# A change to a kernel

A Trainium2 kernel in Tile for eight cores. Each change is traced through the code before it is run; then its result is given, and at the end why.

## The inputs

From the reference program:

~~~python
kernel_name = 'mk_cond_seq_d2_seqx_r4_2e5cb8'
~~~

The reference program's inputs, by name, type and shape, before any split over the cores:

~~~text
x: bfloat16 [2, 1024, 256]
cond_2048: bfloat16 [2, 512]
mask_BxS_ff1: bfloat16 [2, 1024]
mask_BxSx1_fk1: bfloat16 [2, 1024, 1]
L0_cond_norm_w: bfloat16 [256]
L0_cond_norm_b: bfloat16 [256]
L0_cond_q_w: bfloat16 [256, 256]
L0_cond_q_b: bfloat16 [256]
L0_cond_k_w: bfloat16 [256, 256]
L0_cond_k_b: bfloat16 [256]
L0_cond_v_w: bfloat16 [256, 256]
L0_cond_v_b: bfloat16 [256]
L0_cond_emb_w: bfloat16 [512, 512]
L0_cond_emb_b: bfloat16 [512]
L0_cond_sb_norm_w: bfloat16 [256]
L0_cond_sb_norm_b: bfloat16 [256]
L0_cond_out_w: bfloat16 [256, 256]
L0_cond_out_b: bfloat16 [256]
L1_cond_ln_w: bfloat16 [256]
L1_cond_ln_b: bfloat16 [256]
L1_cond_Wq: bfloat16 [256, 256]
L1_cond_bq: bfloat16 [256]
L1_cond_Wk: bfloat16 [256, 256]
L1_cond_bk: bfloat16 [256]
L1_cond_Wv: bfloat16 [256, 256]
L1_cond_bv: bfloat16 [256]
L1_cond_W_emb: bfloat16 [512, 512]
L1_cond_b_emb: bfloat16 [512]
L1_cond_ln2_w: bfloat16 [256]
L1_cond_ln2_b: bfloat16 [256]
L1_cond_W_out: bfloat16 [256, 256]
L1_cond_b_out: bfloat16 [256]
~~~

## The kernel

This version passes the check below.

~~~python
import ml_dtypes
import numpy as np
from concourse import bass, mybir
from concourse.kernels.custom_comms.operand import DstId, remote_transfer
from concourse.libnrt import PhysicalAddress, get_dma_mask_from_physical, logical_to_physical_core_id
AF = mybir.ActivationFunctionType
OP = mybir.AluOpType
AX = mybir.AxisListType
ET = mybir.EngineType
F32 = mybir.dt.float32
I32 = mybir.dt.int32
BF = mybir.dt.bfloat16
EPS = 1e-5
SHIFT = 24.0
GROUPS = [list(range(8))]
def input_shard_spec():
    return {
        "x": ("core_a", None, None),
        "cond_2048": ("core_a", None),
        "mask_BxS_ff1": ("core_a", None),
        "mask_BxSx1_fk1": ("core_a", None, None),
    }
def chip_of(arm):
    rank = arm.logical % 8
    phys = lambda r: logical_to_physical_core_id(arm.logical - rank + r, arm.node_id_4, trn_type="TRN2")
    assert phys(rank) == int(arm) % 128 and all(phys(r) // 8 == phys(rank) // 8 for r in range(8))
    return rank, phys(rank), phys
def run(*gens):
    res = [None] * len(gens)
    live = list(range(len(gens)))
    while live:
        for i in list(live):
            try:
                next(gens[i])
            except StopIteration as e:
                res[i] = e.value
                live.remove(i)
    return res
def stagger(first, second):
    order = [0, 1, 0, 0, 1, 0, 1, 0, 0, 0, 0, 0, 0, 0]
    gens, res = [first, second], [None, None]
    for i in order + [0, 1, 1, 1] * 40:
        try:
            if gens[i] is not None:
                next(gens[i])
        except StopIteration as e:
            res[i], gens[i] = e.value, None
    return res
def kernel(tc, ins, outs):
    nc = tc.nc
    x, out = ins["x"], outs[0]
    pid_sp = nc.sync.partition_id()
    ctab = np.zeros((128, 134), np.float32)
    ctab[:, 0:128] = np.eye(128)
    for p in range(128):
        ctab[p, 128 + (p // 16) % 2] = 1.0
        ctab[p, 130 + p // 32] = 1.0
    const_dram = nc.inline_tensor(ctab.astype(ml_dtypes.bfloat16), name="ctab")
    with (
        tc.sbuf_pool(name="w", bufs=1) as wp,
        tc.sbuf_pool(name="a", bufs=2) as ap,
        tc.psum_pool(name="pss", bufs=2) as pss,
        tc.psum_pool(name="psa", bufs=2) as psa,
        tc.psum_pool(name="psm", bufs=2) as psm,
        tc.manual_schedule(engines={ET.PE, ET.Activation, ET.DVE, ET.SP, ET.Pool}),
    ):
        def bank(name, dt=F32):
            return psm.tile([128, 512] if dt == F32 else [128, 1024], dt, name=name, tag="m")
        def abank(name, dt=F32):
            return psa.tile([128, 512] if dt == F32 else [128, 1024], dt, name=name, tag="acc")
        def sbank(name, dt=F32):
            return pss.tile([128, 1024] if dt == F32 else [128, 2048], dt, name=name, tag="s")
        wq = wp.tile([128, 2, 256], BF, name="wq")
        wk = wp.tile([128, 2, 256], BF, name="wk")
        wv = wp.tile([128, 2, 256], BF, name="wv")
        ct = wp.tile([128, 134], BF, name="ct")
        pcv = lambda w: w.rearrange("(c p) n -> p c n", p=128)
        nc.gpsimd.dma_start(out=wq[:], in_=pcv(ins["L0_cond_q_w"][:, :]))
        nc.gpsimd.dma_start(out=wk[:], in_=pcv(ins["L0_cond_k_w"][:, :]))
        nc.gpsimd.dma_start(out=wv[:], in_=pcv(ins["L0_cond_v_w"][:, :]))
        ident, par, ind = ct[:, 0:128], ct[:, 128:130], ct[:, 130:134]
        xq = [wp.tile([128, 2, 256], BF, name=f"xq{i}") for i in range(4)]
        def xload(i):
            nc.sync.dma_start(out=xq[i][:], in_=x[0, bass.ds(((pid_sp + i) & 3) * 256, 256), :].rearrange("(t p) d -> p t d", p=128))
        xload(0)
        rows1 = wp.tile([6, 128], BF, name="rows1")
        nc.scalar.dma_start(out=ct[:], in_=const_dram[:, :])
        for i, k in enumerate(["L0_cond_norm_w", "L0_cond_norm_b", "L0_cond_q_b"]):
            nc.scalar.dma_start(out=rows1[2 * i:2 * i + 2, :], in_=ins[k][:].rearrange("(c p) -> c p", p=128))
        rowsm = wp.tile([8, 128], BF, name="rowsm")
        for i in range(4):
            o = ((pid_sp + i) & 3) * 256
            nc.sync.dma_start(out=rowsm[2 * i:2 * i + 2, :], in_=ins["mask_BxS_ff1"][0, bass.ds(o, 256)].rearrange("(t p) -> t p", p=128))
        xload(1)
        def brow(name):
            t = wp.tile([128, 256], BF, name="b_" + name)
            nc.sync.dma_start(out=t[:], in_=ins[name][:].partition_broadcast(128))
            return t
        vb = brow("L0_cond_v_b")
        xload(2)
        xload(3)
        rows2 = wp.tile([26, 128], BF, name="rows2")
        r = 0
        rix = {}
        for k, ap_ in [("cond", ins["cond_2048"][0])] + [(k, ins[k][:]) for k in [
                "L0_cond_emb_b", "L0_cond_sb_norm_w", "L0_cond_sb_norm_b",
                "L1_cond_ln_w", "L1_cond_ln_b", "L1_cond_bq", "L1_cond_b_emb", "L1_cond_ln2_w", "L1_cond_ln2_b"]]:
            n = ap_.shape[0] // 128
            nc.sync.dma_start(out=rows2[r:r + n, :], in_=ap_.rearrange("(c p) -> c p", p=128))
            rix[k] = r
            r += n
        m1row = wp.tile([2, 128], BF, name="m1row")
        nc.sync.dma_start(out=m1row[:], in_=ins["mask_BxSx1_fk1"][0, bass.ds((pid_sp & 3) * 256, 256), 0].rearrange("(t p) -> t p", p=128))
        def wload(name, nk):
            t = wp.tile([128, nk, ins[name].shape[1]], BF, name="w_" + name)
            nc.sync.dma_start(out=t[:], in_=pcv(ins[name][:, :]))
            return t
        we0 = wload("L0_cond_emb_w", 4)
        wo0 = wload("L0_cond_out_w", 2)
        ob0 = brow("L0_cond_out_b")
        we1 = wload("L1_cond_W_emb", 4)
        wk1 = wload("L1_cond_Wk", 2)
        wv1 = wload("L1_cond_Wv", 2)
        wq1 = wload("L1_cond_Wq", 2)
        bv1 = brow("L1_cond_bv")
        wo1 = wload("L1_cond_W_out", 2)
        bo1 = brow("L1_cond_b_out")
        zt = wp.tile([128, 512], BF, name="zt")
        nc.vector.memset(zt[:], 0.0)
        act0 = wp.tile([1, 1], F32, name="act0")
        nc.vector.memset(act0[:], 0.0)
        nc.scalar.activation(act0[:], act0[:], AF.Exp)
        vt = wp.tile([128, 8, 16, 17], BF, name="vt")
        v1 = wp.tile([128, 2, 8, 33], BF, name="v1")
        nc.gpsimd.memset(v1[:, :, :, 32:33], 1.0)
        def g_rstd(src, name):
            s6 = ap.tile([128, 6], F32, name="s6_" + name, tag="s6", bufs=4)
            mv = ap.tile([128, 2], F32, name="mv_" + name, tag="mv", bufs=8)
            ve = ap.tile([128, 1], F32, name="ve_" + name, tag="ve", bufs=4)
            hv = ap.tile([128, 1], F32, name="hv_" + name, tag="hv", bufs=4)
            yi = ap.tile([128, 1], I32, name="yi_" + name, tag="yi", bufs=4)
            nc.vector.bn_stats(s6[:], src)
            yield
            nc.vector.bn_aggr(mv[:], s6[:])
            yield
            nc.vector.tensor_scalar(ve[:], mv[:, 1:2], EPS, None, OP.add)
            yield
            nc.vector.tensor_scalar(hv[:], mv[:, 1:2], EPS, -0.5, OP.add, OP.mult)
            nc.vector.tensor_scalar(yi[:], ve[:].bitcast(I32), -0.5, float(0x5F3759DF), OP.mult, OP.add)
            yield
            y = yi[:].bitcast(F32)
            for it in range(2):
                a = ap.tile([128, 1], F32, name=f"na{it}_" + name, tag="na", bufs=4)
                y2 = ap.tile([128, 1], F32, name=f"ny{it}_" + name, tag=f"ny{it}", bufs=8)
                nc.vector.scalar_tensor_tensor(a[:], y, hv[:], y, OP.mult, OP.mult)
                yield
                nc.vector.scalar_tensor_tensor(y2[:], a[:], 1.5, y, OP.add, OP.mult)
                yield
                y = y2[:]
            return mv[:, 0:1], y
        def g_norm(src, name):
            mean, rs = yield from g_rstd(src, name)
            xh = ap.tile([128, 256], BF, name="xh_" + name, tag="xh", bufs=6)
            nc.vector.tensor_scalar(xh[:], src, mean, rs, OP.subtract, OP.mult)
            yield
            return xh
        def g_bn(srcs, name):
            T = len(srcs)
            mv = wp.tile([128, T, 2], F32, name="mvb_" + name)
            s6s = []
            for t in range(T):
                s6 = ap.tile([128, 6], F32, name=f"s6b_{name}{t}", tag="s6b", bufs=4)
                nc.vector.bn_stats(s6[:], srcs[t])
                s6s.append(s6)
                yield
            for t in range(T):
                nc.vector.bn_aggr(mv[:, t, :], s6s[t][:])
                yield
            return mv
        def pool_rstd(mv, T, name):
            sm = lambda n, dt=F32: wp.tile([128, T], dt, name=f"{n}_{name}")
            ve, hv, yi, a, nm = sm("bve"), sm("bhv"), sm("byi", I32), sm("ba"), sm("bnm")
            g = nc.gpsimd
            g.tensor_scalar(ve[:], mv[:, :, 1], EPS, None, OP.add)
            g.tensor_scalar(hv[:], mv[:, :, 1], EPS, -0.5, OP.add, OP.mult)
            g.tensor_scalar(yi[:], ve[:].bitcast(I32), -0.5, float(0x5F3759DF), OP.mult, OP.add)
            y = yi[:].bitcast(F32)
            for it in range(2):
                y2 = sm(f"by{it}")
                g.tensor_tensor(a[:], y, y, OP.mult)
                g.tensor_tensor(a[:], a[:], hv[:], OP.mult)
                g.tensor_scalar(a[:], a[:], 1.5, None, OP.add)
                g.tensor_tensor(y2[:], a[:], y, OP.mult)
                y = y2[:]
            return y
        def warm(n, name, cols=512):
            w = sbank("warm" + name)
            for _ in range(n):
                nc.tensor.matmul(w[:, 0:cols], lhsT=zt[:, 0:128], rhs=zt[:, 0:cols], start=True, stop=True)
        nw = lambda c: c1[:, c:c + 1]
        nb = lambda c: c1[:, 2 + c:3 + c]
        qb = lambda c: c1[:, 4 + c:5 + c]
        qp = wp.tile([128, 2, 2, 8, 128], BF, name="qp")
        nc.vector.memset(qp[:, 0], 0.0)
        nc.gpsimd.memset(qp[:, 1], 0.0)
        kT = wp.tile([128, 2, 8, 128], BF, name="kT")
        parb = par.unsqueeze(2).to_broadcast([128, 2, 128])
        warm(6, "0")
        c1 = wp.tile([128, 6], F32, name="c1")
        pt = bank("pt_r1", BF)
        nc.tensor.transpose(pt[:, 0:6], rows1[:], ident[0:6, 0:6])
        warm(5, "1")
        mcol = wp.tile([128, 8], F32, name="mcol")
        kw = wp.tile([128, 8], F32, name="kw")
        vbm = wp.tile([128, 8, 256], BF, name="vbm")
        xTo = [[wp.tile([128, 128], BF, name=f"xTo{t}{c}") for c in range(2)] for t in range(2)]
        def v_evac(m, pv):
            nc.vector.scalar_tensor_tensor(vt[:, m, :, 0:16], pv.rearrange("p (h d) -> p h d", h=16), mcol[:, m:m + 1], vbm[:, m, :].rearrange("p (h d) -> p h d", h=16), OP.mult, OP.add)
        def own_tp(t, xh, alloc, act):
            tp = [alloc(f"tpo{t}{c}", BF) for c in range(2)]
            for c in range(2):
                nc.tensor.transpose(tp[c][:, 0:128], xh[:, c * 128:c * 128 + 128], ident)
            if act:
                nc.scalar.activation(xTo[t][0][:], tp[0][:, 0:128], AF.Identity, bias=nb(0), scale=nw(0))
            else:
                nc.vector.tensor_scalar(xTo[t][0][:], tp[0][:, 0:128], nw(0), nb(0), OP.mult, OP.add)
            nc.scalar.activation(xTo[t][1][:], tp[1][:, 0:128], AF.Identity, bias=nb(1), scale=nw(1))
        def own_mm(t, c, w, p):
            for k in range(2):
                nc.tensor.matmul(p[:, 0:128], lhsT=w[:, k, c * 128:c * 128 + 128], rhs=xTo[t][k][:], start=k == 0, stop=k == 1)
        def own_qmm(t, c, alloc):
            pq = alloc(f"pqo{t}{c}")
            own_mm(t, c, wq, pq)
            return pq
        def own_qev(t, c, pq, split):
            q2 = ap.tile([128, 2, 128], BF, name=f"q2{t}{c}", tag="q2")
            nc.vector.scalar_tensor_tensor(q2[:], pq[:, 0:128].unsqueeze(1).to_broadcast([128, 2, 128]), qb(c), parb, OP.add, OP.mult)
            for i in range(4):
                o, s_ = qp[32 * i:32 * i + 32, t, c, 2 * i:2 * i + 2, :], q2[32 * i:32 * i + 32]
                if split[i] == "a":
                    nc.scalar.activation(o, s_, AF.Copy)
                else:
                    nc.vector.tensor_copy(o, s_)
        def own_q(t, c, alloc, split):
            own_qev(t, c, own_qmm(t, c, alloc), split)
        def own_vmm(t):
            pv = bank(f"pvo{t}")
            for k in range(2):
                nc.tensor.matmul(pv[:, 0:256], lhsT=xTo[t][k][:], rhs=wv[:, k, :], start=k == 0, stop=k == 1)
            return pv
        def own_vev(t, pv):
            v_evac(t, pv[:, 0:256])
        def g_c1():
            for _ in range(3):
                yield
            nc.vector.tensor_copy(c1[:], pt[:, 0:6])
        def masks():
            pm = abank("pt_m", BF)
            nc.tensor.transpose(pm[:, 0:8], rowsm[:], ident[0:8, 0:8])
            nc.vector.tensor_copy(mcol[:], pm[:, 0:8])
            nc.vector.tensor_scalar(kw[:], mcol[:], -1.0, 1.0e6, OP.add, OP.mult)
            nc.scalar.activation(kw[:], kw[:], AF.Exp)
        def masks2():
            nc.vector.tensor_tensor(mcol[:], mcol[:], kw[:], OP.mult)
            nc.gpsimd.tensor_copy(vt[:, :, :, 16], kw[:].unsqueeze(2).to_broadcast([128, 8, 16]))
            for m in range(2):
                nc.gpsimd.tensor_scalar(vbm[:, m, :], vb[:], mcol[:, m:m + 1], 0.0, OP.mult, OP.add)
        seq = [(p, t) for p, t in [(0, 0), (0, 1), (1, 0), (1, 1), (2, 0), (3, 0), (2, 1), (3, 1)]]
        units = [(t, 2 * p + ml, c) for p, t in seq for ml in range(2) for c in range(2)]
        NU = len(units)
        stile = {}
        acc = [None, None]
        seen = [0, 0]
        def emit_s(k):
            t, m, c = units[k]
            s = sbank(f"s{k}").rearrange("p (j a n) -> p j a n", j=2, a=4)
            stile[k] = s
            for j in range(2):
                r = slice(64 * j, 64 * j + 64)
                nc.tensor.matmul(s[:, j], lhsT=kT[r, c, m, :], rhs=qp[r, t, c, 4 * j:4 * j + 4, :], start=True, stop=True)
        def emit_exp(k):
            s = stile.pop(k)
            pe = ap.tile([128, 8, 128], BF, name=f"p{k}", tag="pe", bufs=4)
            nc.scalar.activation(pe[:].rearrange("p a n -> p (a n)"), s.rearrange("p a b n -> p (a b n)"), AF.Exp, bias=-SHIFT)
            return pe
        def emit_pv(k, pe):
            t, m, c = units[k]
            if acc[t] is None:
                acc[t] = abank(f"acc{t}")
            seen[t] += 1
            for j in range(8):
                h = 8 * c + j
                nc.tensor.matmul(acc[t][:, 17 * h:17 * h + 17], lhsT=pe[:, j, :], rhs=vt[:, m, h, :], start=seen[t] == 1 and j == 0, stop=seen[t] >= 15, skip_group_check=True)
        def xh_of(p, mv, rs, o):
            xhs = []
            for t in range(2):
                xh = ap.tile([128, 256], BF, name=f"xh_p{p}{t}", tag="xh", bufs=6)
                nc.vector.tensor_scalar(xh[:], xq[p][:, t, :], mv[:, o + t, 0:1], rs[:, o + t:o + t + 1], OP.subtract, OP.mult)
                xhs.append(xh)
            return xhs
        def vbm_of(p):
            for t in range(2):
                nc.gpsimd.tensor_scalar(vbm[:, 2 * p + t, :], vb[:], mcol[:, 2 * p + t:2 * p + t + 1], 0.0, OP.mult, OP.add)
        def g_rest(gb):
            mv = run(gb)[0]
            rs = pool_rstd(mv, 4, "p23")
            vbm_of(2)
            vbm_of(3)
            yield
            x2 = xh_of(2, mv, rs, 0)
            x3 = xh_of(3, mv, rs, 2)
            yield
            yield from g_pair(2, x2)
            yield from g_pair(3, x3)
        def g_pair(p, xhs):
            tp = bank(f"tp{p}", BF)
            v = tp[:, 0:512].rearrange("p (c t n) -> p c t n", c=2, t=2)
            for c in range(2):
                for t in range(2):
                    nc.tensor.transpose(v[:, c, t, :], xhs[t][:, c * 128:c * 128 + 128], ident)
            xt = ap.tile([128, 2, 256], BF, name=f"xt{p}", tag="xt")
            for c in range(2):
                nc.vector.tensor_scalar(xt[:, c, :], v[:, c].rearrange("p t n -> p (t n)"), nw(c), nb(c), OP.mult, OP.add)
            yield
            for c in range(2):
                pk = bank(f"pk{p}{c}")
                for k in range(2):
                    nc.tensor.matmul(pk[:, 0:256], lhsT=wk[:, k, c * 128:c * 128 + 128], rhs=xt[:, k, :], start=k == 0, stop=k == 1)
                nc.vector.tensor_copy(kT[:, c, 2 * p:2 * p + 2, :].rearrange("p t n -> p (t n)"), pk[:, 0:256])
            yield
            for t in range(2):
                pv = bank(f"pv{p}{t}")
                for k in range(2):
                    nc.tensor.matmul(pv[:, 0:256], lhsT=xt[:, k, t * 128:t * 128 + 128], rhs=wv[:, k, :], start=k == 0, stop=k == 1)
                v_evac(2 * p + t, pv[:, 0:256])
            yield
        xh0, xh1, _ = run(g_norm(xq[0][:, 0, :], "o0"), g_norm(xq[0][:, 1, :], "o1"), g_c1())
        own_tp(0, xh0, bank, False)
        gst = g_bn([xq[1][:, t, :] for t in range(2)], "p1")
        masks()
        next(gst)
        next(gst)
        warm(1, "2")
        pk = sbank("pko00")
        own_mm(0, 0, wk, pk)
        nc.scalar.activation(kT[:, 0, 0, :], pk[:, 0:128], AF.Copy)
        own_q(0, 0, sbank, "vvva")
        own_tp(1, xh1, abank, True)
        pk = bank("pko01")
        own_mm(0, 1, wk, pk)
        nc.scalar.activation(kT[:, 1, 0, :], pk[:, 0:128], AF.Copy)
        masks2()
        own_q(0, 1, bank, "vvvv")
        mv1 = run(gst)[0]
        rs1 = pool_rstd(mv1, 2, "p1")
        emit_s(0)
        for c in range(2):
            pk = abank(f"pko1{c}")
            own_mm(1, c, wk, pk)
            nc.vector.tensor_copy(kT[:, c, 1, :], pk[:, 0:128])
        pv0 = own_vmm(0)
        pq10 = own_qmm(1, 0, bank)
        emit_s(1)
        own_vev(0, pv0)
        own_qev(1, 0, pq10, "vvvv")
        pq11 = own_qmm(1, 1, abank)
        pv1 = own_vmm(1)
        own_vev(1, pv1)
        own_qev(1, 1, pq11, "vvvv")
        xhp1 = xh_of(1, mv1, rs1, 0)
        vbm_of(1)
        c2 = wp.tile([128, 28], F32, name="c2")
        c2c = lambda k, c: c2[:, rix[k] + c:rix[k] + c + 1]
        m1c = c2[:, 26:28]
        sc = wp.tile([128, 4], BF, name="sc")
        kmb = wp.tile([128, 2], F32, name="kmb")
        m1k = wp.tile([128, 2], F32, name="m1k")
        k1w = wp.tile([128, 2], F32, name="k1w")
        vbm1 = wp.tile([128, 2, 256], BF, name="vbm1")
        r0 = wp.tile([128, 2, 256], F32, name="r0")
        halves = [wp.tile([128, 4], F32, name=f"hf{i}") for i in range(2)]
        def g_cond():
            pt = bank("pt_r2", BF)
            nc.tensor.transpose(pt[:, 0:26], rows2[:], ident[0:26, 0:26])
            nc.tensor.transpose(pt[:, 26:28], m1row[:], ident[0:2, 0:2])
            nc.vector.tensor_copy(c2[:], pt[:, 0:28])
            yield
            ctn = wp.tile([128, 4], F32, name="ctn")
            cc0 = c2[:, rix["cond"]:rix["cond"] + 4]
            nc.scalar.activation(ctn[:], cc0, AF.Tanh, scale=0.5)
            nc.vector.scalar_tensor_tensor(ctn[:], ctn[:], 1.0, cc0, OP.add, OP.mult)
            nc.vector.tensor_scalar(sc[:], ctn[:], 0.5, None, OP.mult)
            nc.vector.tensor_scalar(kmb[:], m1c, -1.0, 1.0e6, OP.add, OP.mult)
            for t in range(2):
                nc.gpsimd.tensor_scalar(vbm1[:, t, :], bv1[:], m1c[:, t:t + 1], 0.0, OP.mult, OP.add)
                nc.gpsimd.tensor_tensor(r0[:, t, :], xq[0][:, t, :], ob0[:], OP.add)
            yield
            for li, (we, kb, kw_, kb2) in enumerate([(we0, "L0_cond_emb_b", "L0_cond_sb_norm_w", "L0_cond_sb_norm_b"), (we1, "L1_cond_b_emb", "L1_cond_ln2_w", "L1_cond_ln2_b")]):
                pe_ = bank("pe_" + kb)
                for j in range(4):
                    for k in range(4):
                        nc.tensor.matmul(pe_[:, j:j + 1], lhsT=we[:, k, j * 128:j * 128 + 128], rhs=sc[:, k:k + 1], start=k == 0, stop=k == 3)
                    if j == 1:
                        yield
                e = wp.tile([128, 4], F32, name="e_" + kb)
                f = 1.0 if li else 0.5
                nc.vector.tensor_tensor(e[:], pe_[:, 0:4], c2[:, rix[kb]:rix[kb] + 4], OP.add)
                if not li:
                    nc.vector.tensor_scalar(e[:], e[:], 0.5, None, OP.mult)
                g = wp.tile([128, 2], F32, name="g_" + kb)
                nc.vector.tensor_scalar(g[:], e[:, 0:2], f, None, OP.add)
                hf = halves[li]
                nc.vector.tensor_tensor(hf[:, 0:2], g[:], c2[:, rix[kw_]:rix[kw_] + 2], OP.mult)
                nc.vector.tensor_tensor(hf[:, 2:4], g[:], c2[:, rix[kb2]:rix[kb2] + 2], OP.mult)
                nc.vector.tensor_tensor(hf[:, 2:4], hf[:, 2:4], e[:, 2:4], OP.add)
                yield
        def g_tail(yv, rz, H, half, resid, wo, name, dt_out, hidden=False, silu=False):
            dh = 256 // H
            yn = ap.tile([128, 256], F32, name="yn_" + name, tag="yn")
            nc.vector.tensor_tensor(yn[:].rearrange("p (h d) -> p h d", h=H), yv, rz.unsqueeze(2).to_broadcast([128, H, dh]), OP.mult)
            yield
            xh = yield from g_norm(yn[:], name)
            if hidden:
                v = [bank(f"tp{c}_" + name, BF)[:, 0:128] for c in range(2)]
            else:
                v = [sbank(f"tp{c}_" + name, BF)[:, 0:128] for c in range(2)]
            hs = ap.tile([128, 2, 128], BF, name="hs_" + name, tag="hs")
            for c in range(2):
                nc.tensor.transpose(v[c], xh[:, c * 128:c * 128 + 128], ident)
            yield
            if silu:
                for c in range(2):
                    nc.scalar.activation(hs[:, c], v[c], AF.Silu, bias=half[:, 2 + c:3 + c], scale=half[:, c:c + 1])
            elif hidden:
                th = ap.tile([128, 2, 128], F32, name="th_" + name, tag="th")
                u = ap.tile([128, 2, 128], F32, name="u_" + name, tag="u")
                for c in range(2):
                    nc.vector.tensor_scalar(u[:, c], v[c], half[:, c:c + 1], half[:, 2 + c:3 + c], OP.mult, OP.add)
                nc.scalar.activation(th[:], u[:], AF.Tanh)
                nc.vector.scalar_tensor_tensor(hs[:], th[:], 1.0, u[:], OP.add, OP.mult)
            else:
                th = ap.tile([128, 2, 128], F32, name="th_" + name, tag="th")
                u = ap.tile([128, 2, 128], F32, name="u_" + name, tag="u")
                nc.vector.tensor_scalar(u[:, 1], v[1], half[:, 1:2], half[:, 3:4], OP.mult, OP.add)
                nc.scalar.activation(th[:, 0], v[0], AF.Tanh, bias=half[:, 2:3], scale=half[:, 0:1])
                nc.scalar.activation(th[:, 1], v[1], AF.Tanh, bias=half[:, 3:4], scale=half[:, 1:2])
                nc.vector.tensor_scalar(u[:, 0], v[0], half[:, 0:1], half[:, 2:3], OP.mult, OP.add)
                for c in range(2):
                    nc.vector.scalar_tensor_tensor(hs[:, c], th[:, c], 1.0, u[:, c], OP.add, OP.mult)
            yield
            po = bank("po_" + name)
            for k in range(2):
                nc.tensor.matmul(po[:, 0:256], lhsT=hs[:, k, :], rhs=wo[:, k, :], start=k == 0, stop=k == 1)
            xo = ap.tile([128, 256], dt_out, name="xo_" + name, tag="xo_" + name)
            nc.vector.tensor_tensor(xo[:], po[:, 0:256], resid, OP.add)
            yield
            return xo
        def g_tail0(t, hidden):
            a = acc[t][:, 0:272].rearrange("p (h e) -> p h e", e=17)
            rz = ap.tile([128, 16], F32, name=f"rz0{t}", tag="rz0")
            nc.vector.reciprocal(rz[:], a[:, :, 16])
            yield
            return (yield from g_tail(a[:, :, 0:16], rz[:], 16, halves[0], r0[:, t, :], wo0, f"t0{t}", F32, hidden))
        eqT = wp.tile([128, 2, 2, 128], BF, name="eqT")
        ek = wp.tile([128, 2, 256], BF, name="ek")
        r1 = wp.tile([128, 2, 256], F32, name="r1")
        rzq = wp.tile([128, 2, 8], F32, name="rzq")
        attp = [None]
        x1 = [None, None]
        def g_front(t):
            name = f"f{t}"
            xh = yield from g_norm(x1[t][:], name)
            tp = [sbank(f"tp{c}_" + name, BF) for c in range(2)]
            xt = [ap.tile([128, 128], BF, name=f"xt{c}_" + name, tag=f"xt1{c}") for c in range(2)]
            for c in range(2):
                nc.tensor.transpose(tp[c][:, 0:128], xh[:, c * 128:c * 128 + 128], ident)
            yield
            nc.vector.tensor_scalar(xt[0][:], tp[0][:, 0:128], c2c("L1_cond_ln_w", 0), c2c("L1_cond_ln_b", 0), OP.mult, OP.add)
            nc.scalar.activation(xt[1][:], tp[1][:, 0:128], AF.Identity, bias=c2c("L1_cond_ln_b", 1), scale=c2c("L1_cond_ln_w", 1))
            yield
            pk = bank("pk1_" + name)
            pv = bank("pv1_" + name)
            for w, p in ((wk1, pk), (wv1, pv)):
                for k in range(2):
                    nc.tensor.matmul(p[:, 0:256], lhsT=xt[k][:], rhs=w[:, k, :], start=k == 0, stop=k == 1)
            nc.scalar.activation(ek[:, t, :], pk[:, 0:256], AF.Exp, bias=kmb[:, t:t + 1])
            yield
            nc.vector.scalar_tensor_tensor(v1[:, t, :, 0:32], pv[:, 0:256].rearrange("p (h d) -> p h d", h=8), m1c[:, t:t + 1], vbm1[:, t, :].rearrange("p (h d) -> p h d", h=8), OP.mult, OP.add)
            yield
            if attp[0] is None:
                attp[0] = abank("attp")
            for h in range(8):
                c, i = h // 4, h % 4
                nc.tensor.matmul(attp[0][32 * i:32 * i + 32, c * 33:c * 33 + 33], lhsT=ek[:, t, 32 * h:32 * h + 32], rhs=v1[:, t, h, :], start=t == 0 and c == 0, stop=t == 1, skip_group_check=True)
            yield
            return xt
        def g_q1(t, xt):
            for c in range(2):
                pq = sbank(f"pq1_{t}{c}")
                for k in range(2):
                    nc.tensor.matmul(pq[:, 0:128], lhsT=wq1[:, k, c * 128:c * 128 + 128], rhs=xt[k][:], start=k == 0, stop=k == 1)
                nc.scalar.activation(eqT[:, c, t, :], pq[:, 0:128], AF.Exp, bias=c2c("L1_cond_bq", c))
            yield
            pz = bank(f"pz{t}")
            for c in range(2):
                nc.tensor.matmul(pz[:, 4 * c:4 * c + 4], lhsT=eqT[:, c, t, :], rhs=ind, start=True, stop=True)
            nc.vector.reciprocal(rzq[:, t, :], pz[:, 0:8])
            nc.gpsimd.tensor_tensor(r1[:, t, :], x1[t][:], bo1[:], OP.add)
            yield
        def g_a():
            x1[0] = yield from g_tail0(0, True)
            return (yield from g_front(0))
        plan = {}
        def put(k0, g, n):
            for i in range(n):
                plan.setdefault(k0 + i, []).append(g)
        put(3, g_pair(1, xhp1), 3)
        gb = g_bn([xq[p][:, t, :] for p in (2, 3) for t in range(2)], "p23")
        put(4, gb, 1)
        put(4, gb, 1)
        gr = g_rest(gb)
        gc = g_cond()
        for k, g in ((5, gr), (7, gc), (8, gr), (9, gc), (10, gr), (12, gr), (13, gr), (14, gr), (16, gr), (17, gr), (18, gc), (19, gc), (20, gc), (21, gc)):
            put(k, g, 1)
        allg = [wp.tile([128, 8, 256], BF, name=f"allg{t}") for t in range(2)]
        ga = None
        for k in range(NU):
            pe = emit_exp(k)
            if k + 2 < NU:
                emit_s(k + 2)
            emit_pv(k, pe)
            for g in plan.get(k, []):
                next(g, None)
            if k == 23:
                ga = g_a()
                for _ in range(11):
                    next(ga)
            if k in (27, 28, 29):
                next(ga)
            if k == 22:
                for t in range(2):
                    nc.gpsimd.memset(allg[t][:], 0.0)
            if k == 30:
                for _ in range(9):
                    next(ga)
        def g_b():
            x1[1] = yield from g_tail0(1, False)
            return (yield from g_front(1))
        xt1 = run(g_b(), ga)
        att = wp.tile([128, 66], F32, name="att")
        nc.vector.tensor_copy(att[:], attp[0][:, 0:66])
        every = wp.tile([128, 4, 66], F32, name="every")
        with tc.collective(replica_groups=GROUPS, shared_outs=[every[:]], sems=1, alternate_barrier_sems=True) as cc:
            for arm in tc.SwitchCoreId([ET.Pool], n=256):
                rank, src, phys = chip_of(arm)
                taken, transfers = 0, []
                for r in range(rank & 4, (rank & 4) + 4):
                    free = get_dma_mask_from_physical(src, phys(r)) & ~taken
                    mask = sum(1 << e for e in [e for e in range(16) if free >> e & 1][:4])
                    taken |= mask
                    to = PhysicalAddress.from_phys(phys(r))
                    transfers.append(remote_transfer(dst_ids=[DstId(rid=to.rid, pnc=to.pnc)], dma_engine_mask=mask, remote_sem=cc.sems[0].sem, src=att[:], dst=every[:, rank & 3, :]))
                cc.remote_dma_fused(transfers)
            cc.wait_inc(cc.sems[0], 16, acquire=[every[:]])
        run(g_q1(0, xt1[1]), g_q1(1, xt1[0]))
        nc.scalar.activation(act0[:], act0[:], AF.Silu)
        asum = wp.tile([128, 2, 33], F32, name="asum")
        nc.vector.tensor_reduce(asum[:].rearrange("p a b -> p (a b)"), every[:].rearrange("p s f -> p f s"), axis=AX.X, op=OP.add)
        rk = wp.tile([128, 2], F32, name="rk")
        nc.vector.reciprocal(rk[:], asum[:, :, 32])
        abd = wp.tile([128, 2, 128], BF, name="abd")
        indb = ind.unsqueeze(2).to_broadcast([128, 4, 32])
        for c in range(2):
            nc.vector.scalar_tensor_tensor(abd[:, c, :].rearrange("p (i l) -> p i l", i=4), asum[:, c, 0:32].unsqueeze(1).to_broadcast([128, 4, 32]), rk[:, c:c + 1], indb, OP.mult, OP.mult)
        of = out.rearrange("b s d -> (b s) d").rearrange("(r t p) d -> t p r d", t=2, p=128)
        def g_out(t):
            py = abank(f"py{t}")
            for c in range(2):
                nc.tensor.matmul(py[:, c * 128:c * 128 + 128], lhsT=eqT[:, c, t, :], rhs=abd[:, c, :], start=True, stop=True)
            yield
            xo = yield from g_tail(py[:, 0:256].rearrange("p (h d) -> p h d", h=8), rzq[:, t, :], 8, halves[1], r1[:, t, :], wo1, f"t1{t}", BF, silu=True)
            return xo
        xos = stagger(g_out(0), g_out(1))
        with tc.collective(replica_groups=GROUPS, shared_outs=[a_[:] for a_ in allg], sems=2, alternate_barrier_sems=True) as cc:
            for arm in tc.SwitchCoreId([ET.Pool], n=256):
                rank, src, phys = chip_of(arm)
                legal = get_dma_mask_from_physical(src, phys(0))
                eng = [e for e in range(16) if legal >> e & 1][-8:]
                to = PhysicalAddress.from_phys(phys(0))
                for t in range(2):
                    cc.remote_dma(allg[t][:, rank, :], xos[t][:], remote_sem=cc.sems[t], pid=to.pnc, routing_id=to.rid, dma_engine_mask=sum(1 << e for e in eng))
                if rank == 0:
                    for t in range(2):
                        cc.wait_inc(cc.sems[t], 8 * 8, acquire=[allg[t][:]])
        for t in range(2):
            (nc.sync if t else nc.scalar).dma_start(out=of[t], in_=allg[t][:])
~~~

## The check

Each version is built for the chip and then run in the instruction-level simulator with its race detector on. The run must end, and the outputs must be finite and agree with the reference within bounds. A version can fail by a data race, a semaphore race, a deadlock, NaN or inf, wrong values, a read of memory that it has not written, or a refusal by the build. The simulator fills memory that was never written with NaN and refuses most reads of bytes that still belong to an earlier tile. Tile gives a tile its slot at its first write; tiles of one tag take their slots in the order in which the code first writes them, while other ready work may be reordered; a deadlock over slots is found when the kernel is built. The race detector takes semaphore waits and drains, with what follows from them, as order. Queue order serves between TensorE's matmuls and transposes, except in the row-tile case below; on another engine it does not order a compute instruction's write after an earlier compute instruction's read, whatever the distance. It also counts as data races, when nothing orders them, two engines on one PSUM bank and 32-partition quadrant, reads included; two matmuls from different row tiles of one tiling mode into one bank and quadrant; and two Pool instructions in which different Q7 cores both read or both write the same 16 partitions, the cores being counted from each operand's start partition. A wait on an engine's compute instruction covers its earlier compute instructions. Most reads of SBUF or PSUM bytes last written under another tensor's name are refused, padding included.

## Change 1, to the kernel above

~~~diff
--- before.py
+++ after.py
@@ -37,15 +37,12 @@
                 live.remove(i)
     return res
 def stagger(first, second):
-    order = [0, 1, 0, 0, 1, 0, 1, 0, 0, 0, 0, 0, 0, 0]
-    gens, res = [first, second], [None, None]
-    for i in order + [0, 1, 1, 1] * 40:
-        try:
-            if gens[i] is not None:
-                next(gens[i])
-        except StopIteration as e:
-            res[i], gens[i] = e.value, None
-    return res
+    order = [(0, 1), (1, 1), (0, 2), (1, 1), (0, 1), (1, 1), (0, 8), (1, 5), (0, 1), (1, 3), (0, 1), (1, 3)]
+    gens = [first, second]
+    for i, n in order:
+        for _ in range(n):
+            next(gens[i])
+    return run(first, second)
 def kernel(tc, ins, outs):
     nc = tc.nc
     x, out = ins["x"], outs[0]
@@ -301,17 +298,18 @@
         def vbm_of(p):
             for t in range(2):
                 nc.gpsimd.tensor_scalar(vbm[:, 2 * p + t, :], vb[:], mcol[:, 2 * p + t:2 * p + t + 1], 0.0, OP.mult, OP.add)
-        def g_rest(gb):
+        def g_other(p):
+            gb = g_bn([xq[p][:, t, :] for t in range(2)], f"p{p}")
+            next(gb)
+            next(gb)
+            yield
             mv = run(gb)[0]
-            rs = pool_rstd(mv, 4, "p23")
-            vbm_of(2)
-            vbm_of(3)
-            yield
-            x2 = xh_of(2, mv, rs, 0)
-            x3 = xh_of(3, mv, rs, 2)
-            yield
-            yield from g_pair(2, x2)
-            yield from g_pair(3, x3)
+            rs = pool_rstd(mv, 2, f"p{p}")
+            vbm_of(p)
+            yield
+            xhs = xh_of(p, mv, rs, 0)
+            yield
+            yield from g_pair(p, xhs)
         def g_pair(p, xhs):
             tp = bank(f"tp{p}", BF)
             v = tp[:, 0:512].rearrange("p (c t n) -> p c t n", c=2, t=2)
@@ -475,7 +473,10 @@
             for c in range(2):
                 nc.tensor.transpose(tp[c][:, 0:128], xh[:, c * 128:c * 128 + 128], ident)
             yield
-            nc.vector.tensor_scalar(xt[0][:], tp[0][:, 0:128], c2c("L1_cond_ln_w", 0), c2c("L1_cond_ln_b", 0), OP.mult, OP.add)
+            if t == 0:
+                nc.scalar.activation(xt[0][:], tp[0][:, 0:128], AF.Identity, bias=c2c("L1_cond_ln_b", 0), scale=c2c("L1_cond_ln_w", 0))
+            else:
+                nc.vector.tensor_scalar(xt[0][:], tp[0][:, 0:128], c2c("L1_cond_ln_w", 0), c2c("L1_cond_ln_b", 0), OP.mult, OP.add)
             nc.scalar.activation(xt[1][:], tp[1][:, 0:128], AF.Identity, bias=c2c("L1_cond_ln_b", 1), scale=c2c("L1_cond_ln_w", 1))
             yield
             pk = bank("pk1_" + name)
@@ -515,14 +516,17 @@
             for i in range(n):
                 plan.setdefault(k0 + i, []).append(g)
         put(3, g_pair(1, xhp1), 3)
-        gb = g_bn([xq[p][:, t, :] for p in (2, 3) for t in range(2)], "p23")
-        put(4, gb, 1)
-        put(4, gb, 1)
-        gr = g_rest(gb)
-        gc = g_cond()
-        for k, g in ((5, gr), (7, gc), (8, gr), (9, gc), (10, gr), (12, gr), (13, gr), (14, gr), (16, gr), (17, gr), (18, gc), (19, gc), (20, gc), (21, gc)):
+        g2, g3, gc = g_other(2), g_other(3), g_cond()
+        for k, g in ((4, g2), (4, g2), (6, g3), (6, g3), (7, gc), (9, gc), (9, g2), (10, g2), (12, g2), (13, g2), (13, g3), (14, g3), (16, g3), (17, g3), (18, gc), (19, gc), (20, gc), (21, gc)):
             put(k, g, 1)
         allg = [wp.tile([128, 8, 256], BF, name=f"allg{t}") for t in range(2)]
+        def fill(n, cols=384):
+            w = bank("fill")
+            for _ in range(n):
+                nc.tensor.matmul(w[:, 0:cols], lhsT=zt[:, 0:128], rhs=zt[:, 0:cols], start=True, stop=True)
+        def step(g, n=1):
+            for _ in range(n):
+                next(g)
         ga = None
         for k in range(NU):
             pe = emit_exp(k)
@@ -533,20 +537,22 @@
                 next(g, None)
             if k == 23:
                 ga = g_a()
-                for _ in range(11):
-                    next(ga)
-            if k in (27, 28, 29):
-                next(ga)
-            if k == 22:
-                for t in range(2):
-                    nc.gpsimd.memset(allg[t][:], 0.0)
+                step(ga, 11)
+            if k == 27:
+                step(ga, 1)
+            if k == 29:
+                step(ga, 2)
             if k == 30:
-                for _ in range(9):
-                    next(ga)
+                step(ga, 6)
+            if k in (6, 8, 9, 10, 15) or 18 <= k <= 28:
+                fill(1)
         def g_b():
             x1[1] = yield from g_tail0(1, False)
             return (yield from g_front(1))
-        xt1 = run(g_b(), ga)
+        gb = g_b()
+        for who, n in ((gb, 1), (ga, 1), (gb, 1), (ga, 2), (gb, 1), (ga, 1), (gb, 3), (ga, 1), (gb, 2), (ga, 1), (gb, 4), (ga, 1), (gb, 1), (ga, 1)):
+            step(who, n)
+        xt1 = run(gb, ga)
         att = wp.tile([128, 66], F32, name="att")
         nc.vector.tensor_copy(att[:], attp[0][:, 0:66])
         every = wp.tile([128, 4, 66], F32, name="every")
~~~

### Trace

1. The hunks, in order.
   - `stagger`: a list of (generator, count) pairs with bare `next`, then `run(first, second)`.
   - `g_rest` becomes `g_other(p)`: statistics, `pool_rstd`, `vbm_of`, `xh_of` and `g_pair` per p. Tags s6b, xh, xt and m; new names `mvb_p2`, `mvb_p3` and their small tiles.
   - `g_front`: for t == 0 `xt[0]` comes from the scalar engine.
   - Plan: new slots for g2 and g3; new helpers `fill` (tag m) and `step`.
   - Main loop: `ga` is advanced 11, 1, 2, 6; `fill(1)` at many k; the block `if k == 22:` with `nc.gpsimd.memset(allg[t][:], 0.0)` is gone.
   - Tail: explicit interleaving of `gb` and `ga`, then `run(gb, ga)`.

2. `stagger`: can a bare `next` raise StopIteration? `g_out` yields once, and `g_tail` yields 14 times (yn 1, `g_norm` 9, transposes 1, activation 1, output 1 gives 13, to be checked against `g_rstd`). Recount of `g_rstd`: stats, aggr, ve, hv/yi, then 2 x 2 = 8; `g_norm` adds one, so 9. `g_tail` is 13 and `g_out` is 14. The order gives generator 0: 1+2+1+8+1+1 = 14, and generator 1: 1+1+1+5+3+3 = 14. The 14th `next` lands on the last yield, so nothing raises, and `run` collects both return values. At count 12 generator 0 does its transposes (last of `(0, 8)`), at 13 the Silu reads them. Generator 1 stands at 8 after `(1, 5)` and at 11 after the first `(1, 3)`; its transposes are count 12, after generator 0 has read its two s tiles. The slots are free in program order.

3. `g_other`: yields are 1 (two `bn_stats`), 1 (aggr, rstd, vbm), 1 (xh), 3 from `g_pair` = 6. Plan for g2: k = 4, 4, 9, 10, 12, 13. For g3: 6, 6, 13, 14, 16, 17. Both six.
   Is kT ready for `emit_s(k + 2)`? Units 16 to 19 are p = 2, so `emit_s(16)` is issued at k = 14; kT for p = 2 is written at k = 12 and vt at k = 13, read at k = 16. For p = 3, `emit_s(20)` is at k = 18; kT comes at k = 16, vt at 17, read at 20. p = 1 keeps k = 3, 4, 5, before `emit_s(8)` at k = 6. Closed.

4. Tags under `g_other`. s6b has 4 buffers: the p = 3 pair reuses the p = 1 pair, already read by `bn_aggr`. xh has 6: `xh_p30` is the seventh and reuses `xh_o0`, whose transposes are long past. xt has 2: `xt3` at k = 14 reuses `xt1`, last read at k = 5. `rs[:, o + t:o + t + 1]` with o = 0 fits the [128, 2] tile. The Pool work is on SBUF only.

5. `g_cond` yields 2 + 2 x 2 = 6; plan 7, 9, 18, 19, 20, 21. At k = 18 `pe_` stays open over a yield while `fill(1)` takes the second m slot; at k = 19 `pe_` is read before the next fill. c2 from k = 7 and r0 from k = 9 precede their readers. Closed.

6. `ga` counts. `g_tail0` yields 1 + 13 = 14: rz 1, yn 2, `g_norm` 3 to 11, transposes 12, activation 13, output 14. So 11 at k = 23 stops after xh, 12 at k = 27, 13 and 14 at k = 29. `g_front`: `g_norm` 9, transposes, xt, ek, v1, attp = 14, total 28. After k = 30 `ga` is at 20. The tail list gives `ga` 1+2+1+1+1+1+1 = 8, reaching 28, and `gb` 1+1+1+3+2+4+1 = 13. No StopIteration escapes `step`.

7. Fill against the open transposes: does the fill at k = 27 close a cycle? With `hidden` true, `tp0` and `tp1` are both `bank`, filling both m slots, and their readers `u[:, c]` come at k = 29. The fill matmuls at k = 27 and 28 need a slot that those VectorE operations free. Those operations need only the transposes, issued on TensorE before the fill, plus `halves[0]`, ready by k = 19. Between k = 27 and 29 no other VectorE instruction is emitted that waits for TensorE work behind the fill. The wait runs TensorE to VectorE and ends there; TensorE stalls, but there is no cycle. Then `po` at count 14 takes a slot after a fill that nobody reads. Closed, provided slots are assigned by the schedule and not at the call, as described for a first write.

8. Tail interleaving. `ga` 24 takes two s tiles, 25 reads them on ScalarE; `gb` reaches its own two at count 12, after `ga` 26. `pk1`/`pv1` of `ga` are read at 26 and 27; `po` of `gb` comes in `run`, later. `attp` takes the acc slot of `acc[0]`, already read. `start=t == 0 and c == 0` is still issued first, because `ga` 28 precedes `gb`'s front. `run(gb, ga)` keeps `xt1[1]` as t = 0's result.

9. `xt[0]` on ScalarE: PSUM input, fp32 `[128, 1]` bias and scale columns of c2, bf16 output in SBUF. The Trainium skill page "ScalarE: Activation LUTs" allows per-partition pointers for both, and the formula is the same affine.

10. The removed memset: who writes `allg` now? The only writers left are `cc.remote_dma(allg[t][:, rank, :], xos[t][:], ... pid=to.pnc, routing_id=to.rid ...)` with `to = PhysicalAddress.from_phys(phys(0))`. Every rank sends to rank 0. Rank 0 receives slices 0 to 7, all [128, 8, 256], and waits `8 * 8` on each semaphore. Its tile is complete.
    On ranks 1 to 7 nothing arrives and nothing is local. `shared_outs` declares the tile but moves no bytes. Yet the last lines stand outside any rank test: `dma_start(out=of[t], in_=allg[t][:])` runs on all eight cores. It reads 128 x 8 x 256 bf16 elements per tile that no instruction wrote. Before the change the zeros at k = 22 were those bytes. `every` needs no memset, since four ranks of each half fill its four slots; `allg` is not like it.

11. Weighing. Counts, slots and data order close. The unwritten `allg` on seven cores is certain on every schedule. It shows as a read of never-written memory, or as NaN in those cores' `out`. What is uncertain is whether the check looks at cores other than 0, whose output was only zeros before. The forecast is a failure on the unwritten read, with NaN as its second face.

Verdict before the run: it reads memory that it has not written, or goes out of bounds (chance of passing: 30 in 100).

### Result

The version read memory that it had not written, or went out of bounds.

~~~text
concourse.bass_interp.WorkerFailure: Worker process crashed during simulation: 2 (exit code 1), 3 (exit code 1), 4 (exit code 1), 5 (exit code 1), 6 (exit code 1), 7 (exit code 1)
Worker 2 raised RuntimeError: Attempt to read data for sbuf tensor allg0_382 (id: 89) accessed memory that's uninitialized
(The other workers' errors are in this exception's `raised`, and on stderr.)
~~~

## Trying a fix

Step 10 found this. Workers 2 to 7 refuse `allg0_382`, the tile `allg[0]`: only rank 0 receives slices, yet every core runs `in_=allg[t][:]`. Worker 8 is not listed, but its code path is the same. The repair restores both zero fills at `k == 22`.

~~~diff
--- before.py
+++ after.py
@@ -545,4 +545,7 @@
             if k == 30:
                 step(ga, 6)
+            if k == 22:
+                for t in range(2):
+                    nc.gpsimd.memset(allg[t][:], 0.0)
             if k in (6, 8, 9, 10, 15) or 18 <= k <= 28:
                 fill(1)
~~~

Both memsets cover all [128, 8, 256] elements before either collective, so the final reads find zeros on ranks 1 to 7 and received slices on rank 0. They are Pool writes to SBUF, take no new space and stand where the passing kernel had them. The build and most of the simulation already ran. What remains is a race or wrong value from the new interleaving that the crash hid, which steps 2 to 9 make unlikely. Chance of passing: 90 in 100.

The patched version passed the check.

The run confirms that the unwritten read was the fault and that the kept interleaving passes the check; the version was not run on a chip, and no hunk was tested alone. The patch cures the read and gives up only the removal of the fill. "Workers 2 to 7 refuse `allg0_382`" is too wide: the message prints that refusal for worker 2 alone, and for the others an exit code. The same fill could also stand elsewhere in the code before the second collective; that was not run.

## Why change 1 failed

The rule that decides the case is in the check: a version may not read memory that it has not written. Before the change the local zero fill met that rule on the cores that receive nothing; declaring a buffer in `shared_outs` writes no bytes.

On a chip (not run) rank 0's data would be whole, and ranks 1 to 7 would store whatever SBUF held. Whether anyone uses those outputs is not printed, so harm there is unclear.

The trace in hindsight. Step 10 decided it. Step 2 has one false phrase, "`g_tail` yields 14 times": it is 1 + 9 + 1 + 1 + 1 = 13, as its own bracket finds, and `g_out` has 14. The other counts hold on recount: 6 yields for `g_other`, 28 for `ga`, 8 and 13 in the tail list.

The doubt in step 11, whether cores other than 0 matter, is settled: the simulator stops on their read before any comparison. Step 7 rested on a description of slot assignment; the patched version keeps those fills and passes, so that worry closes for the check. The runs showed no second fault.

To carry over. When an initialising memset of a receive buffer is removed, list which ranks and which slices each send reaches, and check every later read for bytes that on its rank neither a send nor a local write fills.
